# A change to a kernel

A Trainium2 kernel in raw Bass. Each change is traced through the code before it is run; then its result is given, and at the end why.

## The inputs

From the reference program:

~~~python
kernel_name = 'mk_gnn_resnorm_d1_gnn_r8_1375a5'
_drawn_inputs = setup_inputs
def setup_inputs(seed: int=0):
    np.random.seed(seed)
    _w = jnp.asarray
    def _rec_inputs():
        import jax
        import jax.numpy as jnp
        _gk = jax.random.key(seed)
        x = -0.000202 + 1 * jax.random.normal(jax.random.fold_in(_gk, 1), (6250, 128), jnp.float32)
        _s = jax.random.randint(jax.random.fold_in(_gk, 2), (50000,), 0, 6250, jnp.int32)
        _d = jax.random.randint(jax.random.fold_in(_gk, 3), (50000,), 0, 6250, jnp.int32)
        _loop = jnp.arange(6250, dtype=jnp.int32)
        src = jnp.concatenate([_s, _d, _loop])
        dst = jnp.concatenate([_d, _s, _loop])
        _o = jnp.argsort(dst, stable=True)
        src = src[_o]
        dst = dst[_o]
        edge_type_40 = jax.random.randint(jax.random.fold_in(_gk, 13), (106250,), 0, 40, jnp.int32)
        return (x, src, dst, edge_type_40)
    x, src, dst, edge_type_40 = _rec_inputs()
    def _L0_gnn_setup():
        import jax, jax.numpy as jnp
        import numpy as np
        N, E, D, R = (6250, 200000, 128, 40)
        DIFFUSION_STEPS = 1
        key = jax.random.key(seed)
        ks = jax.random.split(key, 8)
        return {'h': jax.random.normal(ks[0], (N, D), dtype=jnp.float32), 'rFeatures': jax.random.normal(ks[1], (R, D), dtype=jnp.float32), 'relation_weights': jax.random.normal(ks[2], (R, D, D), dtype=jnp.float32) * (1.0 / np.sqrt(D)), 'loop_weight': jax.random.normal(ks[3], (D, D), dtype=jnp.float32) * (1.0 / np.sqrt(D)), 'norm': jax.random.uniform(ks[4], (N, 1), dtype=jnp.float32), 'edge_src': jax.random.randint(ks[5], (E,), 0, N, dtype=jnp.int32), 'edge_dst': jax.random.randint(ks[6], (E,), 0, N, dtype=jnp.int32), 'edge_type': jax.random.randint(ks[7], (E,), 0, R, dtype=jnp.int32)}
    _L0_gnn_all = _L0_gnn_setup()
    _L0_gnn_in = {k: v for k, v in _L0_gnn_all.items() if k in ('rFeatures', 'relation_weights', 'loop_weight')}
    del _L0_gnn_all
    return {'x': x, 'src': src, 'dst': dst, 'edge_type_40': edge_type_40, 'L0_gnn_rFeatures': _L0_gnn_in['rFeatures'], 'L0_gnn_relation_weights': _L0_gnn_in['relation_weights'], 'L0_gnn_loop_weight': _L0_gnn_in['loop_weight']}
def setup_inputs(seed=0):
    import zlib
    import numpy as np
    out = dict(_drawn_inputs(seed))
    spreads = {}
    factors = {}
    for name, (base, spread) in spreads.items():
        noise = np.random.default_rng([zlib.crc32(name.encode()), seed]).standard_normal(out[name].shape)
        drawn = base * np.exp(spread * noise) if base else spread * noise
        out[name] = jnp.asarray(drawn.astype(out[name].dtype))
    for name, factor in factors.items():
        out[name] = (out[name] * factor).astype(out[name].dtype)
    return out
~~~

## The kernel

This version passes the check below. Parts that the changes do not touch are left out, as marked.

~~~python
from contextlib import ExitStack
import concourse.bass as bass
from concourse import mybir
ALU = mybir.AluOpType
AX = mybir.AxisListType
F32 = mybir.dt.float32
BF16 = mybir.dt.bfloat16
FP16 = mybir.dt.float16
I32 = mybir.dt.int32
P = 128
N, E, D, R = 6250, 106250, 128, 40
EPS = 1e-05
BLOCK = P
BLOCKS = -(-N // BLOCK)
LAST_ROWS = N - (BLOCKS - 1) * BLOCK
TPB = 17
TILES = BLOCKS * TPB
FULL = E // P
REST = E - FULL * P
assert TILES * P >= E
WIN = 12
COLS = R + 1
SEGS = 4
SEG = BLOCK + WIN
AHEAD = 3
COLS_T = TILES + AHEAD
POS = 20
HALF = 9
HALVES = [range(0, HALF), range(HALF, TPB)]
SUMS_FROM = 2
SUMS_TO = 15
LN_STEPS = 10
G_NODES = 448
G_CHUNKS = BLOCKS * BLOCK // G_NODES
G_RELS = 4
G_GROUPS = R // G_RELS
G_SETUP = 2
G_STEPS = 3 + R + 3 * G_CHUNKS
assert G_CHUNKS * G_NODES == BLOCKS * BLOCK and G_GROUPS * G_RELS == R
ROWS = 50
XP = N // ROWS
CHUNK = 10
CHUNKS = ROWS // CHUNK
PARTS = 3
def bank_of(k):
    return 4 if k == TPB - 1 else k % 4
def tiles_back(k):
    return TPB if k == TPB - 1 else 4 if k >= 4 else 5
def build(nc, x, src_main, src_rest, dst_main, dst_rest, type_main, type_rest, r_features, relation_w, loop_w, out):
    with ExitStack() as ctx:
        def sb(name, shape, dt):
            return ctx.enter_context(nc.sbuf_tensor(name, shape, dt))
        def psum(name, shape, dt=F32):
            return ctx.enter_context(nc.psum_tensor(name, shape, dt))
        def sem(name):
            return ctx.enter_context(nc.semaphore(name))
        x_parts = nc.dram_tensor("x_parts", [N, PARTS * D], BF16, kind="Internal").ap()
        w = sb("w", [P, COLS, D], F32)
        loop = sb("loop", [P, D], F32)
        ident = sb("ident", [P, P], F32)
        ones = sb("ones", [P, P], F32)
        src = sb("src", [P, COLS_T], I32)
        dst = sb("dst", [P, COLS_T], I32)
        typ = sb("typ", [P, COLS_T], I32)
        dst_f = sb("dst_f", [P, COLS_T], F32)
        typ_f = sb("typ_f", [P, COLS_T], F32)
        rel_f = sb("rel_f", [P, COLS_T], F32)
        key_f = sb("key_f", [P, COLS_T], F32)
        seg_i = sb("seg_i", [1, COLS_T], I32)
        off_i = sb("off_i", [1, COLS_T], I32)
        pos = sb("pos", [1, BLOCKS, POS], I32)
        iota = sb("iota", [P, R * WIN], FP16)
        iota_i = sb("iota_i", [P, R * WIN], I32)
        ring = sb("ring", [P, COLS, SEGS * SEG], F32)
        flat = ring[:].rearrange("p r n -> p (r n)")
        x_all = flat[0:XP, 0:ROWS * D]
        x_rem = flat[0:XP, ROWS * D:2 * ROWS * D]
        parts_all = flat[0:XP, 2 * ROWS * D:2 * ROWS * D + ROWS * D * PARTS // 2].bitcast(BF16).rearrange(
            "p (n c d) -> p n c d", c=PARTS, d=D)
        zeros = sb("zeros", [P, COLS, WIN], F32)
        blk_i = sb("blk_i", [1, TILES], I32)
        gap = sb("gap", [1, TILES], F32)
        worst = sb("worst", [P, 8], F32)
        broken = sb("broken", [P, 8], F32)
        broken_sum = sb("broken_sum", [1, 1], F32)
        general = sb("general", [1, 4], I32)
        g_at = [0]
        def piece(cols):
            g_at[0] += cols
            return flat[:, g_at[0] - cols:g_at[0]]
        g_agg, g_cnt = piece(BLOCKS * BLOCK), piece(BLOCKS * BLOCK)
        g_rows, g_rows_t, g_msg, g_type = (piece(P) for _ in range(4))
        g_hot, g_mask, g_from = piece(G_NODES), piece(R), piece(G_CHUNKS)
        idx = [sb(f"idx{h}", [P, len(HALVES[h])], I32) for h in range(2)]
        rows = sb("rows", [P, TPB, PARTS, D], BF16)
        hot = sb("hot", [P, TPB, R * WIN], BF16)
        hot_node = sb("hot_node", [P, TPB, WIN], BF16)
        hot_type = sb("hot_type", [P, TPB, P], BF16)
        agg_sb = sb("agg_sb", [P, BLOCK], F32)
# ... lines 100 to 126 left out
        iota_done = sem("iota_done")
        const_done = sem("const_done")
        split_act = sem("split_act")
        split_dve = sem("split_dve")
        parts_stored = sem("parts_stored")
        meta = sem("meta")
        lo_spread = sem("lo_spread")
        pos_ready = sem("pos_ready")
# ... lines 135 to 144 left out
        g_parts = sem("g_parts")
        idx_loaded = [sem(f"idx_loaded{h}") for h in range(2)]
        gathered = [sem(f"gathered{k}") for k in range(TPB)]
        hot_ready = sem("hot_ready")
        tile_done = sem("tile_done")
        copied = sem("copied")
        added = sem("added")
        merged = sem("merged")
        cleared = sem("cleared")
        sums_done = sem("sums_done")
        agg_ready = sem("agg_ready")
# ... lines 156 to 160 left out
        def at_least(eng, s, v):
            if not isinstance(v, int) or v > 0:
                eng.wait_ge(s, v)
        def known(i, low):
            return not isinstance(i, int) or i >= low
        def seg_start(eng, block):
            if isinstance(block, int):
                return block % SEGS * SEG
            return eng.snap((block % SEGS) * SEG, min_val=0, max_val=(SEGS - 1) * SEG)
        def positions(eng, regs, i):
            eng.load(regs, pos[0:1, i, 0:TPB] if isinstance(i, int) else pos[:].rearrange("p b k -> p (b k)")[
                0:1, bass.ds(i * POS, TPB)])
            return [eng.snap(r, min_val=0, max_val=SEGS * SEG - WIN - 1) for r in regs]
# ... lines 174 to 187 left out
        def column(t):
            return slice(t, t + 1) if isinstance(t, int) else bass.ds(t, 1)
# ... lines 190 to 199 left out
        def _(sp):
# ... lines 201 to 203 left out
            for c in range(CHUNKS):
                n = slice(c * CHUNK, (c + 1) * CHUNK)
                sp.dma_start(x_all.rearrange("p (n d) -> p n d", d=D)[:, n], x_v[:, n]).then_inc(x_loaded[c], 16)
                if c == 0:
                    sp.wait_ge(padded, 1)
                    for t, rest in ((src, src_rest), (dst, dst_rest), (typ, type_rest)):
                        sp.dma_start(t[0:REST, FULL:FULL + 1], rest).then_inc(edges_loaded, 16)
            sp.dma_start(w[:, 0:R, :], relation_w.rearrange("r d f -> d r f")).then_inc(w_loaded, 16)
            sp.wait_ge(const_done, 1)
            sp.dma_start(w[0:R, R, :], r_features).then_inc(w_loaded, 16)
            sp.dma_start(loop[:], loop_w).then_inc(w_loaded, 16)
            sp.dma_start(x_blk[:], x[0:P, :]).then_inc(x_blk_loaded, 16)
            parts_v = x_parts.rearrange("(p n) c -> p n c", n=ROWS)
            for c in range(CHUNKS):
                n = slice(c * CHUNK, (c + 1) * CHUNK)
                sp.wait_ge(split_dve, 2 * (c + 1))
                sp.dma_start(parts_v[:, n], parts_all[:, n].rearrange("p n c d -> p n (c d)")).then_inc(
                    parts_stored, 16)
            sp.wait_ge(edges_loaded, 6 * 16)
            def load_indices(i):
                for h, ks in enumerate(HALVES):
                    if known(i, 1):
                        for k in ks:
                            sp.wait_ge(gathered[k], i * 16)
                    t = i * TPB + ks[0]
                    sp.dma_start(idx[h][:], src[:, t:t + len(ks)] if isinstance(i, int) else src[
                        :, bass.ds(t, len(ks))]).then_inc(idx_loaded[h], 16)
            def in_order():
                load_indices(0)
                with sp.Fori(1, BLOCKS) as i:
                    load_indices(i)
# ... lines 235 to 240 left out
        def _(pool):
            nc.gpsimd.memset(src[:, FULL:], 0)
            nc.gpsimd.memset(typ[:, FULL:], 0)
            nc.gpsimd.memset(dst[:, FULL:], N).then_inc(padded, 1)
            nc.gpsimd.memset(w[:, R, :], 0.0)
            nc.gpsimd.memset(ones[:], 1.0)
            nc.gpsimd.memset(ident[:], 0.0).then_inc(const_done, 1)
            nc.gpsimd.iota(iota_i[:], pattern=[[1, R * WIN]], base=0, channel_multiplier=0)
            nc.gpsimd.iota(blk_i[:], pattern=[[1, BLOCKS], [0, TPB]], base=0, channel_multiplier=0).then_inc(iota_done, 1)
            pool.wait_ge(const_done, 1)
            nc.gpsimd.affine_select(out=ident[:], in_=ident[:], compare_op=ALU.not_equal, fill=1.0, base=0,
                                    pattern=[[-1, P]], channel_multiplier=1).then_inc(const_done, 1)
            used = [pool.alloc_register(f"used{n}") for n in range(2)]
            pool.wait_ge(parts_stored, CHUNKS * 16)
            def gathers(i):
                for h, ks in enumerate(HALVES):
                    pool.wait_ge(idx_loaded[h], (i + 1) * 16)
                    for k in ks:
                        if known(i, 1):
                            now, then = used[k % 2], used[(k + 1) % 2]
                            pool.wait_ge(tile_done, now)
                            pool.reg_add(then, now, 1)
                        pool.indirect_dma_start(
                            rows[:, k].rearrange("p c d -> p (c d)"), None, x_parts,
                            bass.IndirectOffsetOnAxis(ap=idx[h][:, k - ks[0]:k - ks[0] + 1], axis=0),
                        ).then_inc(gathered[k], 16)
            def in_order():
                gathers(0)
                pool.reg_mov(used[TPB % 2], 1)
                with pool.Fori(1, BLOCKS) as i:
                    pool.reg_mov(used[0], used[TPB % 2])
                    gathers(i)
# ... lines 273 to 287 left out
        def _(act):
            for c in range(CHUNKS):
                n = slice(c * CHUNK, (c + 1) * CHUNK)
                m = slice(c * CHUNK * D, (c + 1) * CHUNK * D)
                act.wait_ge(x_loaded[c], 16)
                nc.scalar.copy(parts_all[:, n, 0, :], x_all[:, m].rearrange("p (n d) -> p n d", d=D)).then_inc(
                    split_act, 1)
                act.wait_ge(split_dve, 2 * c + 1)
                nc.scalar.copy(parts_all[:, n, 1, :], x_rem[:, m].rearrange("p (n d) -> p n d", d=D)).then_inc(
                    split_act, 1)
            regs = [act.alloc_register(f"act_pos{k}") for k in range(TPB)]
            def step(i, tiles, sums, fin):
                if tiles:
                    if isinstance(i, int):
                        act.wait_ge(pos_ready, 1)
                    start = positions(act, regs, i)
                for k in range(TPB):
                    if tiles:
                        t = i * TPB + k
                        if k == 0:
                            if isinstance(i, int) and i == 0:
                                act.wait_ge(ring_zero, 1)
                            if known(i, 3):
                                act.wait_ge(cleared, i - 2)
                        act.wait_ge(tile_done, t + 1)
                        at_least(act, copied, t)
                        nc.scalar.copy(ring[:, :, bass.ds(start[k] + 1, WIN - 1)],
                                       win_ps[bank_of(k)][:, :, 1:WIN]).then_inc(copied, 1)
                    if sums and k == 8:
                        c = i - 2
                        if known(i, 3):
                            act.wait_ge(merged, i - 2)
                        at_least(act, fin_done, c)
                        if not tiles or not known(i, 3):
                            act.wait_ge(copied, min(i, BLOCKS) * TPB)
                            act.wait_ge(added, min(i, BLOCKS) * TPB)
                        s = seg_start(act, c)
                        nc.scalar.copy(cnt_sb[:], ring[:, R, bass.ds(s, BLOCK)] if not isinstance(s, int) else
                                       ring[:, R, s:s + BLOCK]).then_inc(agg_ready, 1)
                    if sums and k == TPB - 1:
                        act.wait_ge(sums_done, i - 1)
                        nc.scalar.copy(agg_sb[:], agg_ps[:]).then_inc(agg_ready, 1)
                    if fin:
                        c = i - 3
                        if k == 5:
                            act.wait_ge(ln, c * LN_STEPS + 1)
                            nc.scalar.sqrt(deg_root[:], deg[:]).then_inc(rooted, 1)
                        if k == 10 and known_less(i, BLOCKS + 2):
                            act.wait_ge(ln, c * LN_STEPS + 4)
                            nxt = x[(c + 1) * P:min((c + 2) * P, N), :] if isinstance(c, int) else x[
                                bass.ds((c + 1) * P, P), :]
                            act.dma_start(x_blk[0:nxt.shape[0], :], nxt).then_inc(x_blk_loaded, 16)
                        if k == 12:
                            act.wait_ge(ln, c * LN_STEPS + 8)
                            nc.scalar.sqrt(var_root[:], var_eps[:]).then_inc(rooted, 1)
                        if k == 16:
                            act.wait_ge(ln, (c + 1) * LN_STEPS)
                            to = out[c * P:min((c + 1) * P, N), :] if isinstance(c, int) else out[bass.ds(c * P, P), :]
                            act.dma_start(to, out_sb[0:to.shape[0], :]).then_inc(stored, 16)
# ... lines 347 to 359 left out
            def in_general():
                g_tiles(g_turn)(act)
                g_finish(act, g_finish_step)
# ... lines 363 to 365 left out
        def _(dve):
            done = [0]
            def chain(ins):
                done[0] += 1
                ins.then_inc(meta, 1)
                dve.wait_ge(meta, done[0])
            nc.vector.memset(zeros[:], 0.0)
            dve.wait_ge(iota_done, 1)
            nc.vector.tensor_copy(iota[:], iota_i[:])
            dve.wait_ge(edges_loaded, 6 * 16)
            nc.vector.tensor_copy(typ_f[:], typ[:])
            chain(nc.vector.tensor_copy(dst_f[:], dst[:]))
            dve.wait_ge(lo_spread, 1)
            half = COLS_T // 2
            for b in range(2):
                c = slice(b * half, (b + 1) * half)
                ins = nc.vector.tensor_tensor(rel_f[:, c], dst_f[:, c], lo_ps[b][:, 0:half], ALU.subtract)
            chain(ins)
            first = half - 1
            nc.vector.tensor_tensor(key_f[:, 0:first], dst_f[:, 0:first], lo_ps[0][:, 1:half], ALU.subtract)
            chain(nc.vector.tensor_tensor(key_f[:, first:TILES], dst_f[:, first:TILES],
                                          lo_ps[1][:, 0:TILES - first], ALU.subtract))
            chain(nc.vector.memset(worst[:], 0.0))
            nc.vector.tensor_reduce(worst[:, 0:1], rel_f[:, 0:TILES], AX.X, ALU.max)
            nc.vector.tensor_reduce(worst[:, 1:2], rel_f[:, 0:TILES], AX.X, ALU.min)
            nc.vector.tensor_reduce(worst[:, 2:3], key_f[:, 0:TILES], AX.X, ALU.max)
            chain(nc.vector.tensor_tensor(gap[:], dst_f[0:1, 1:TILES + 1], dst_f[0:1, 0:TILES], ALU.subtract))
            nc.vector.tensor_reduce(worst[0:1, 3:4], gap[:], AX.X, ALU.max)
            nc.vector.tensor_copy(worst[0:1, 4:5], dst_f[0:1, 0:1])
            chain(nc.vector.tensor_scalar(seg_i[:], dst[0:1, :], 7, None, ALU.arith_shift_right))
            chain(nc.vector.tensor_tensor(gap[:], seg_i[:, 0:TILES], blk_i[:], ALU.subtract))
            nc.vector.tensor_reduce(worst[0:1, 5:6], gap[:], AX.X, ALU.max)
            chain(nc.vector.tensor_reduce(worst[0:1, 6:7], gap[:], AX.X, ALU.min))
            for n, (op, limit) in enumerate(((ALU.is_gt, WIN - 1), (ALU.is_lt, 0), (ALU.is_gt, 0), (ALU.is_gt, WIN - 1),
                                             (ALU.is_gt, WIN - 1), (ALU.is_gt, 1), (ALU.is_lt, -1), (ALU.is_gt, 0))):
                ins = nc.vector.tensor_scalar(broken[:, n:n + 1], worst[:, n:n + 1], float(limit), None, op)
# ... lines 402 to 404 left out
            nc.vector.tensor_copy(general[0:1, 0:1], broken_sum[:]).then_inc(path_known, 1)
            chain(nc.vector.scalar_tensor_tensor(out=key_f[:], in0=typ_f[:], scalar=float(WIN), in1=rel_f[:],
                                                 op0=ALU.mult, op1=ALU.add))
            chain(nc.vector.tensor_scalar(seg_i[:], dst[0:1, :], 7, SEGS - 1, ALU.arith_shift_right, ALU.bitwise_and))
            chain(nc.vector.tensor_scalar(off_i[:], dst[0:1, :], BLOCK - 1, None, ALU.bitwise_and))
            nc.vector.scalar_tensor_tensor(
                out=pos[:, :, 0:TPB], in0=seg_i[:, 0:TILES].rearrange("p (b k) -> p b k", k=TPB), scalar=float(SEG),
                in1=off_i[:, 0:TILES].rearrange("p (b k) -> p b k", k=TPB), op0=ALU.mult, op1=ALU.add,
            ).then_inc(pos_ready, 1)
            for c in range(CHUNKS):
                n = slice(c * CHUNK, (c + 1) * CHUNK)
                xv, rv = (a[:, c * CHUNK * D:(c + 1) * CHUNK * D].rearrange("p (n d) -> p n d", d=D)
                          for a in (x_all, x_rem))
                dve.wait_ge(split_act, 2 * c + 1)
                nc.vector.tensor_tensor(rv, xv, parts_all[:, n, 0, :], ALU.subtract).then_inc(split_dve, 1)
                dve.wait_ge(split_act, 2 * c + 2)
                nc.vector.tensor_tensor(parts_all[:, n, 2, :], rv, parts_all[:, n, 1, :], ALU.subtract).then_inc(
                    split_dve, 1)
            regs = [dve.alloc_register(f"dve_pos{k}") for k in range(TPB)]
            def one_hots(t, slot):
                at = slice(t, t + 1) if isinstance(t, int) else bass.ds(t, 1)
                if not isinstance(t, int) or t >= TPB:
                    dve.wait_ge(tile_done, t - TPB + 1)
                nc.vector.tensor_scalar(hot[:, slot], iota[:], key_f[:, at], None, ALU.is_equal)
                nc.vector.tensor_scalar(hot_node[:, slot], iota[:, 0:WIN], rel_f[:, at], None, ALU.is_equal)
                nc.vector.tensor_scalar(hot_type[:, slot], iota[:, 0:P], typ_f[:, at], None, ALU.is_equal).then_inc(
                    hot_ready, 1)
            def finish(c, k):
                if k == 3:
                    dve.wait_ge(fin_done, c + 1)
                    nc.vector.tensor_scalar(deg[:], fin_ps[:, D:D + 1], 1.0, None, ALU.max).then_inc(ln, 1)
                if k == 6:
                    dve.wait_ge(rooted, 2 * c + 1)
                    nc.vector.reciprocal(norm[:], deg_root[:]).then_inc(ln, 1)
                if k == 7:
                    dve.wait_ge(ln, c * LN_STEPS + 2)
                    nc.vector.tensor_scalar(h_sb[:], fin_ps[:, 0:D], norm[:], 0.0, ALU.mult, ALU.max).then_inc(ln, 1)
                if k == 8:
                    dve.wait_ge(ln, c * LN_STEPS + 3)
                    dve.wait_ge(x_blk_loaded, (c + 1) * 16)
                    nc.vector.tensor_tensor(y_sb[:], h_sb[:], x_blk[:], ALU.add).then_inc(ln, 1)
                if k == 9:
                    dve.wait_ge(ln, c * LN_STEPS + 4)
                    nc.vector.reduce_sum(y_sum[:], y_sb[:], AX.X).then_inc(ln, 1)
                    dve.wait_ge(ln, c * LN_STEPS + 5)
                    nc.vector.tensor_scalar(mean[:], y_sum[:], 1.0 / D, None, ALU.mult).then_inc(ln, 1)
                if k == 10:
                    dve.wait_ge(ln, c * LN_STEPS + 6)
                    nc.vector.tensor_scalar(y_mid[:], y_sb[:], mean[:], None, ALU.subtract).then_inc(ln, 1)
                if k == 11:
                    dve.wait_ge(ln, c * LN_STEPS + 7)
                    nc.vector.tensor_tensor_reduce(out=y_sq[:], in0=y_mid[:], in1=y_mid[:], scale=1.0 / D, scalar=EPS,
                                                   op0=ALU.mult, op1=ALU.add, accum_out=var_eps[:]).then_inc(ln, 1)
                if k == 13:
                    dve.wait_ge(rooted, 2 * c + 2)
                    nc.vector.reciprocal(rstd[:], var_root[:]).then_inc(ln, 1)
                if k == 14:
                    dve.wait_ge(ln, c * LN_STEPS + 9)
                    at_least(dve, stored, c * 16)
                    nc.vector.tensor_scalar(out_sb[:], y_mid[:], rstd[:], None, ALU.mult).then_inc(ln, 1)
            def step(i, tiles, sums, fin):
                c = i - 3
                if sums and known(i, 3):
                    last = i * TPB if tiles else BLOCKS * TPB
                    dve.wait_ge(copied, last)
                    dve.wait_ge(added, last)
                    head, tail = seg_start(dve, i - 2), seg_start(dve, i - 3)
                    nc.vector.tensor_tensor(
                        ring[:, :, bass.ds(head, WIN)], ring[:, :, bass.ds(head, WIN)],
                        ring[:, :, bass.ds(tail + BLOCK, WIN)], ALU.add).then_inc(merged, 1)
                    if tiles:
                        dve.wait_ge(merged, i - 2)
                        dve.wait_ge(sums_done, i - 2)
                        dve.wait_ge(agg_ready, 2 * (i - 2))
                        nc.vector.tensor_copy(ring[:, :, bass.ds(tail, WIN)], zeros[:])
                        nc.vector.tensor_copy(ring[:, :, bass.ds(tail + BLOCK, WIN)], zeros[:]).then_inc(cleared, 1)
                if tiles:
                    start = positions(dve, regs, i)
                for k in range(TPB):
                    if tiles:
                        t = i * TPB + k
                        one_hots(t + AHEAD, (k + AHEAD) % TPB)
                        dve.wait_ge(copied, t + 1)
                        at_least(dve, added, t)
                        if k == 0 and known(i, 3):
                            dve.wait_ge(cleared, i - 2)
                        a = ring[:, :, bass.ds(start[k], 1)]
                        nc.vector.tensor_tensor(a, a, win_ps[bank_of(k)][:, :, 0:1], ALU.add).then_inc(added, 1)
                    if fin:
                        finish(c, k)
            def in_order():
                dve.wait_ge(parts_stored, CHUNKS * 16)
                for s in range(SEGS):
                    nc.vector.tensor_copy(ring[:, :, s * SEG:s * SEG + WIN], zeros[:])
                    ins = nc.vector.tensor_copy(ring[:, :, s * SEG + BLOCK:(s + 1) * SEG], zeros[:])
                ins.then_inc(ring_zero, 1)
                dve.wait_ge(ring_zero, 1)
                dve.wait_ge(pos_ready, 1)
                for t in range(AHEAD):
                    one_hots(t, t)
                run(dve, step)
            def g_tile(t):
                n = [t * G_STEPS + G_SETUP]
# ... lines 508 to 529 left out
                    then(nc.vector.tensor_tensor(g_cnt[:, at], g_cnt[:, at], g_cnt_ps, ALU.add))
            def in_general():
                dve.wait_ge(parts_stored, CHUNKS * 16)
                nc.vector.memset(g_agg, 0.0).then_inc(g_step, 1)
                nc.vector.memset(g_cnt, 0.0).then_inc(g_step, 1)
                dve.wait_ge(g_step, G_SETUP)
                g_tiles(g_tile)(dve)
# ... lines 537 to 539 left out
        def _(pe):
# ... lines 541 to 546 left out
            ins.then_inc(lo_spread, 1)
            pe.wait_ge(broken_done, 1)
            nc.tensor.matmul(broken_ps, ones[:, 0:1], broken[:], start=True, stop=True).then_inc(broken_summed, 1)
            pe.wait_ge(w_loaded, 3 * 16)
            def tile(i, k):
                t = i * TPB + k
                pe.wait_ge(gathered[k], (i + 1) * 16)
                pe.wait_ge(hot_ready, t + 1)
                free = t - tiles_back(k) + 1
                at_least(pe, copied, free)
                at_least(pe, added, free)
                ps = win_ps[bank_of(k)][:].rearrange("p r n -> p (r n)")
                for part in range(PARTS):
                    nc.tensor.matmul(ps[:, 0:R * WIN], rows[:, k, part, :], hot[:, k], start=(part == 0),
                                     stop=(part == PARTS - 1))
                nc.tensor.matmul(ps[:, R * WIN:], hot_type[:, k], hot_node[:, k], start=False, stop=True,
                                 skip_group_check=True).then_inc(tile_done, 1)
            def relations(i, rs, seg):
                for r in rs:
# ... lines 566 to 570 left out
            def step(i, tiles, sums, fin):
                if sums:
                    seg = seg_start(pe, i - 2)
                for k in range(TPB):
                    if tiles:
                        tile(i, k)
                    if fin and k == 1:
                        c = i - 3
                        pe.wait_ge(agg_ready, 2 * (c + 1))
                        at_least(pe, ln, (c - 1) * LN_STEPS + 3)
                        nc.tensor.matmul(fin_ps[:, D:D + 1], cnt_sb[:], ones[:, 0:1], start=True, stop=True)
                        nc.tensor.matmul(fin_ps[:, 0:D], agg_sb[:], ident[:], start=True, stop=False)
                        nc.tensor.matmul(fin_ps[:, 0:D], agg_sb[:], loop[:], start=False, stop=True).then_inc(fin_done, 1)
                    if sums and SUMS_FROM <= k < SUMS_TO:
                        if k == SUMS_FROM:
                            if known(i, 3):
                                pe.wait_ge(merged, i - 2)
                            else:
                                pe.wait_ge(copied, i * TPB)
                                pe.wait_ge(added, i * TPB)
                            at_least(pe, agg_ready, 2 * (i - 2))
                        j = k - SUMS_FROM
                        relations(i, range(COLS * j // slots, COLS * (j + 1) // slots), seg)
            def g_tile(t):
                pe.wait_ge(g_gathered, (t + 1) * 16)
                nc.tensor.transpose(g_turn_ps, g_rows, ident[:]).then_inc(g_turned, 1)
                pe.wait_ge(g_copied, t + 1)
                for j in range(G_GROUPS):
                    at_least(pe, g_step, t * G_STEPS + G_SETUP + 3 + j * G_RELS)
                    nc.tensor.matmul(g_prod_ps[:].rearrange("p r f -> p (r f)"), g_rows_t,
                                     w[:, j * G_RELS:(j + 1) * G_RELS, :].rearrange("p r f -> p (r f)"),
                                     start=True, stop=True).then_inc(g_products, 1)
                for q in range(G_CHUNKS):
                    pe.wait_ge(g_step, t * G_STEPS + G_SETUP + 3 + R + 3 * q + 1)
                    nc.tensor.matmul(g_agg_ps, g_msg, g_hot, start=True, stop=True)
                    nc.tensor.matmul(g_cnt_ps, g_type, g_hot, start=True, stop=True).then_inc(g_parts, 1)
# ... lines 607 to 613 left out
            def in_general():
                g_tiles(g_tile)(pe)
                g_finish(pe, g_finish_step)
            path(pe, lambda: run(pe, step), in_general)
def run(eng, step):
    for i in range(4):
        step(i, True, i >= 2, i >= 3)
    with eng.Fori(4, BLOCKS) as i:
        step(i, True, True, True)
    for i in range(BLOCKS, BLOCKS + 3):
        step(i, False, i < BLOCKS + 2, True)
_OUT = (N, D)
def kernel(x, src, dst, edge_type_40, L0_gnn_rFeatures, L0_gnn_relation_weights, L0_gnn_loop_weight):
# ... lines 627 to 638 left out
    args = [nc.dram_tensor(k, a.shape, mybir.dt.from_np(a.dtype), kind="ExternalInput").ap() for k, a in arrays.items()]
    out = nc.dram_tensor("out", _OUT, F32, kind="ExternalOutput").ap()
# ... lines 641 to 644 left out
~~~

## The check

Each version is built for the chip and then run in the instruction-level simulator with its race detector on. The run must end, and the outputs must be finite and agree with the reference within bounds. A version can fail by a data race, a semaphore race, a deadlock, NaN or inf, wrong values, a read of memory that it has not written, or a refusal by the build. The simulator fills memory that was never written with NaN and refuses most reads of bytes that still belong to an earlier tile.

## Change 1, to the kernel above

~~~diff
--- before.py
+++ after.py
@@ -7,6 +7,8 @@
 BF16 = mybir.dt.bfloat16
 FP16 = mybir.dt.float16
 I32 = mybir.dt.int32
+I16 = mybir.dt.int16
+F32R = mybir.dt.float32r
 P = 128
 N, E, D, R = 6250, 106250, 128, 40
 EPS = 1e-05
@@ -20,15 +22,16 @@
 assert TILES * P >= E
 WIN = 12
 COLS = R + 1
-SEGS = 4
+SEGS = 5
 SEG = BLOCK + WIN
-AHEAD = 3
-COLS_T = TILES + AHEAD
-POS = 20
+AHEAD = 5
+COLS_T = TILES + TPB
+POS = 24
+HOTS = 9
 HALF = 9
 HALVES = [range(0, HALF), range(HALF, TPB)]
-SUMS_FROM = 2
-SUMS_TO = 15
+SUMS_FROM = 4
+SUMS_TO = 16
 LN_STEPS = 10
 G_NODES = 448
 G_CHUNKS = BLOCKS * BLOCK // G_NODES
@@ -41,11 +44,13 @@
 XP = N // ROWS
 CHUNK = 10
 CHUNKS = ROWS // CHUNK
-PARTS = 3
+PARTS = 2
 def bank_of(k):
     return 4 if k == TPB - 1 else k % 4
 def tiles_back(k):
     return TPB if k == TPB - 1 else 4 if k >= 4 else 5
+def hot_of(k):
+    return HOTS - 1 if k == TPB - 1 else k % (HOTS - 1)
 def build(nc, x, src_main, src_rest, dst_main, dst_rest, type_main, type_rest, r_features, relation_w, loop_w, out):
     with ExitStack() as ctx:
         def sb(name, shape, dt):
@@ -54,46 +59,49 @@
             return ctx.enter_context(nc.psum_tensor(name, shape, dt))
         def sem(name):
             return ctx.enter_context(nc.semaphore(name))
-        x_parts = nc.dram_tensor("x_parts", [N, PARTS * D], BF16, kind="Internal").ap()
+        x_parts = nc.dram_tensor("x_parts", [N, PARTS * D], F32, kind="Internal").ap()
         w = sb("w", [P, COLS, D], F32)
         loop = sb("loop", [P, D], F32)
         ident = sb("ident", [P, P], F32)
         ones = sb("ones", [P, P], F32)
         src = sb("src", [P, COLS_T], I32)
-        dst = sb("dst", [P, COLS_T], I32)
-        typ = sb("typ", [P, COLS_T], I32)
         dst_f = sb("dst_f", [P, COLS_T], F32)
         typ_f = sb("typ_f", [P, COLS_T], F32)
         rel_f = sb("rel_f", [P, COLS_T], F32)
         key_f = sb("key_f", [P, COLS_T], F32)
-        seg_i = sb("seg_i", [1, COLS_T], I32)
-        off_i = sb("off_i", [1, COLS_T], I32)
-        pos = sb("pos", [1, BLOCKS, POS], I32)
+        pos = sb("pos", [1, BLOCKS, POS], I16)
         iota = sb("iota", [P, R * WIN], FP16)
-        iota_i = sb("iota_i", [P, R * WIN], I32)
         ring = sb("ring", [P, COLS, SEGS * SEG], F32)
         flat = ring[:].rearrange("p r n -> p (r n)")
-        x_all = flat[0:XP, 0:ROWS * D]
-        x_rem = flat[0:XP, ROWS * D:2 * ROWS * D]
-        parts_all = flat[0:XP, 2 * ROWS * D:2 * ROWS * D + ROWS * D * PARTS // 2].bitcast(BF16).rearrange(
-            "p (n c d) -> p n c d", c=PARTS, d=D)
+        def pieces():
+            at = 0
+            while True:
+                cols = yield (flat[:, at - cols:at] if at else None)
+                at += cols
+        def in_ring():
+            made = pieces()
+            next(made)
+            return made.send
+        piece = in_ring()
+        x_all = piece(ROWS * D)[0:XP]
+        parts_all = piece(ROWS * PARTS * D)[0:XP].bitcast(F32R).rearrange("p (n c d) -> p n c d", c=PARTS, d=D)
+        dst, typ = (piece(COLS_T).bitcast(I32) for _ in range(2))
+        seg_i, off_i = (piece(COLS_T)[0:1].bitcast(I32) for _ in range(2))
+        gap = piece(TILES)[0:1]
+        blk_i = piece(TILES)[0:1].bitcast(I32)
+        iota_i = piece(R * WIN).bitcast(I32)
         zeros = sb("zeros", [P, COLS, WIN], F32)
-        blk_i = sb("blk_i", [1, TILES], I32)
-        gap = sb("gap", [1, TILES], F32)
         worst = sb("worst", [P, 8], F32)
         broken = sb("broken", [P, 8], F32)
         broken_sum = sb("broken_sum", [1, 1], F32)
         general = sb("general", [1, 4], I32)
-        g_at = [0]
-        def piece(cols):
-            g_at[0] += cols
-            return flat[:, g_at[0] - cols:g_at[0]]
+        piece = in_ring()
         g_agg, g_cnt = piece(BLOCKS * BLOCK), piece(BLOCKS * BLOCK)
         g_rows, g_rows_t, g_msg, g_type = (piece(P) for _ in range(4))
         g_hot, g_mask, g_from = piece(G_NODES), piece(R), piece(G_CHUNKS)
         idx = [sb(f"idx{h}", [P, len(HALVES[h])], I32) for h in range(2)]
-        rows = sb("rows", [P, TPB, PARTS, D], BF16)
-        hot = sb("hot", [P, TPB, R * WIN], BF16)
+        rows = sb("rows", [P, TPB, PARTS, D], F32R)
+        hot = sb("hot", [P, HOTS, R * WIN], F32R)
         hot_node = sb("hot_node", [P, TPB, WIN], BF16)
         hot_type = sb("hot_type", [P, TPB, P], BF16)
         agg_sb = sb("agg_sb", [P, BLOCK], F32)
@@ -145,6 +153,7 @@
         g_parts = sem("g_parts")
         idx_loaded = [sem(f"idx_loaded{h}") for h in range(2)]
         gathered = [sem(f"gathered{k}") for k in range(TPB)]
+        types_ready = sem("types_ready")
         hot_ready = sem("hot_ready")
         tile_done = sem("tile_done")
         copied = sem("copied")
@@ -208,17 +217,17 @@
                     sp.wait_ge(padded, 1)
                     for t, rest in ((src, src_rest), (dst, dst_rest), (typ, type_rest)):
                         sp.dma_start(t[0:REST, FULL:FULL + 1], rest).then_inc(edges_loaded, 16)
+            parts_v = x_parts.rearrange("(p n) c -> p n c", n=ROWS)
+            for c in range(CHUNKS):
+                n = slice(c * CHUNK, (c + 1) * CHUNK)
+                sp.wait_ge(split_dve, c + 1)
+                sp.dma_start(parts_v[:, n], parts_all[:, n].rearrange("p n c d -> p n (c d)").bitcast(F32)).then_inc(
+                    parts_stored, 16)
             sp.dma_start(w[:, 0:R, :], relation_w.rearrange("r d f -> d r f")).then_inc(w_loaded, 16)
             sp.wait_ge(const_done, 1)
             sp.dma_start(w[0:R, R, :], r_features).then_inc(w_loaded, 16)
             sp.dma_start(loop[:], loop_w).then_inc(w_loaded, 16)
             sp.dma_start(x_blk[:], x[0:P, :]).then_inc(x_blk_loaded, 16)
-            parts_v = x_parts.rearrange("(p n) c -> p n c", n=ROWS)
-            for c in range(CHUNKS):
-                n = slice(c * CHUNK, (c + 1) * CHUNK)
-                sp.wait_ge(split_dve, 2 * (c + 1))
-                sp.dma_start(parts_v[:, n], parts_all[:, n].rearrange("p n c d -> p n (c d)")).then_inc(
-                    parts_stored, 16)
             sp.wait_ge(edges_loaded, 6 * 16)
             def load_indices(i):
                 for h, ks in enumerate(HALVES):
@@ -245,8 +254,8 @@
             nc.gpsimd.memset(w[:, R, :], 0.0)
             nc.gpsimd.memset(ones[:], 1.0)
             nc.gpsimd.memset(ident[:], 0.0).then_inc(const_done, 1)
-            nc.gpsimd.iota(iota_i[:], pattern=[[1, R * WIN]], base=0, channel_multiplier=0)
-            nc.gpsimd.iota(blk_i[:], pattern=[[1, BLOCKS], [0, TPB]], base=0, channel_multiplier=0).then_inc(iota_done, 1)
+            nc.gpsimd.iota(iota_i, pattern=[[1, R * WIN]], base=0, channel_multiplier=0)
+            nc.gpsimd.iota(blk_i, pattern=[[1, BLOCKS], [0, TPB]], base=0, channel_multiplier=0).then_inc(iota_done, 1)
             pool.wait_ge(const_done, 1)
             nc.gpsimd.affine_select(out=ident[:], in_=ident[:], compare_op=ALU.not_equal, fill=1.0, base=0,
                                     pattern=[[-1, P]], channel_multiplier=1).then_inc(const_done, 1)
@@ -261,7 +270,7 @@
                             pool.wait_ge(tile_done, now)
                             pool.reg_add(then, now, 1)
                         pool.indirect_dma_start(
-                            rows[:, k].rearrange("p c d -> p (c d)"), None, x_parts,
+                            rows[:, k].rearrange("p c d -> p (c d)").bitcast(F32), None, x_parts,
                             bass.IndirectOffsetOnAxis(ap=idx[h][:, k - ks[0]:k - ks[0] + 1], axis=0),
                         ).then_inc(gathered[k], 16)
             def in_order():
@@ -292,9 +301,6 @@
                 act.wait_ge(x_loaded[c], 16)
                 nc.scalar.copy(parts_all[:, n, 0, :], x_all[:, m].rearrange("p (n d) -> p n d", d=D)).then_inc(
                     split_act, 1)
-                act.wait_ge(split_dve, 2 * c + 1)
-                nc.scalar.copy(parts_all[:, n, 1, :], x_rem[:, m].rearrange("p (n d) -> p n d", d=D)).then_inc(
-                    split_act, 1)
             regs = [act.alloc_register(f"act_pos{k}") for k in range(TPB)]
             def step(i, tiles, sums, fin):
                 if tiles:
@@ -307,8 +313,8 @@
                         if k == 0:
                             if isinstance(i, int) and i == 0:
                                 act.wait_ge(ring_zero, 1)
-                            if known(i, 3):
-                                act.wait_ge(cleared, i - 2)
+                            if known(i, 4):
+                                act.wait_ge(cleared, i - 3)
                         act.wait_ge(tile_done, t + 1)
                         at_least(act, copied, t)
                         nc.scalar.copy(ring[:, :, bass.ds(start[k] + 1, WIN - 1)],
@@ -371,16 +377,22 @@
                 dve.wait_ge(meta, done[0])
             nc.vector.memset(zeros[:], 0.0)
             dve.wait_ge(iota_done, 1)
-            nc.vector.tensor_copy(iota[:], iota_i[:])
+            nc.vector.tensor_copy(iota[:], iota_i)
             dve.wait_ge(edges_loaded, 6 * 16)
-            nc.vector.tensor_copy(typ_f[:], typ[:])
-            chain(nc.vector.tensor_copy(dst_f[:], dst[:]))
+            nc.vector.tensor_copy(typ_f[:], typ)
+            chain(nc.vector.tensor_copy(dst_f[:], dst))
             dve.wait_ge(lo_spread, 1)
             half = COLS_T // 2
             for b in range(2):
                 c = slice(b * half, (b + 1) * half)
                 ins = nc.vector.tensor_tensor(rel_f[:, c], dst_f[:, c], lo_ps[b][:, 0:half], ALU.subtract)
             chain(ins)
+            for c in range(CHUNKS):
+                n = slice(c * CHUNK, (c + 1) * CHUNK)
+                dve.wait_ge(split_act, c + 1)
+                nc.vector.tensor_tensor(
+                    parts_all[:, n, 1, :], x_all[:, c * CHUNK * D:(c + 1) * CHUNK * D].rearrange("p (n d) -> p n d", d=D),
+                    parts_all[:, n, 0, :].bitcast(F32), ALU.subtract).then_inc(split_dve, 1)
             first = half - 1
             nc.vector.tensor_tensor(key_f[:, 0:first], dst_f[:, 0:first], lo_ps[0][:, 1:half], ALU.subtract)
             chain(nc.vector.tensor_tensor(key_f[:, first:TILES], dst_f[:, first:TILES],
@@ -389,13 +401,13 @@
             nc.vector.tensor_reduce(worst[:, 0:1], rel_f[:, 0:TILES], AX.X, ALU.max)
             nc.vector.tensor_reduce(worst[:, 1:2], rel_f[:, 0:TILES], AX.X, ALU.min)
             nc.vector.tensor_reduce(worst[:, 2:3], key_f[:, 0:TILES], AX.X, ALU.max)
-            chain(nc.vector.tensor_tensor(gap[:], dst_f[0:1, 1:TILES + 1], dst_f[0:1, 0:TILES], ALU.subtract))
-            nc.vector.tensor_reduce(worst[0:1, 3:4], gap[:], AX.X, ALU.max)
+            chain(nc.vector.tensor_tensor(gap, dst_f[0:1, 1:TILES + 1], dst_f[0:1, 0:TILES], ALU.subtract))
+            nc.vector.tensor_reduce(worst[0:1, 3:4], gap, AX.X, ALU.max)
             nc.vector.tensor_copy(worst[0:1, 4:5], dst_f[0:1, 0:1])
             chain(nc.vector.tensor_scalar(seg_i[:], dst[0:1, :], 7, None, ALU.arith_shift_right))
-            chain(nc.vector.tensor_tensor(gap[:], seg_i[:, 0:TILES], blk_i[:], ALU.subtract))
-            nc.vector.tensor_reduce(worst[0:1, 5:6], gap[:], AX.X, ALU.max)
-            chain(nc.vector.tensor_reduce(worst[0:1, 6:7], gap[:], AX.X, ALU.min))
+            chain(nc.vector.tensor_tensor(gap, seg_i[:, 0:TILES], blk_i, ALU.subtract))
+            nc.vector.tensor_reduce(worst[0:1, 5:6], gap, AX.X, ALU.max)
+            chain(nc.vector.tensor_reduce(worst[0:1, 6:7], gap, AX.X, ALU.min))
             for n, (op, limit) in enumerate(((ALU.is_gt, WIN - 1), (ALU.is_lt, 0), (ALU.is_gt, 0), (ALU.is_gt, WIN - 1),
                                              (ALU.is_gt, WIN - 1), (ALU.is_gt, 1), (ALU.is_lt, -1), (ALU.is_gt, 0))):
                 ins = nc.vector.tensor_scalar(broken[:, n:n + 1], worst[:, n:n + 1], float(limit), None, op)
@@ -411,24 +423,21 @@
                 out=pos[:, :, 0:TPB], in0=seg_i[:, 0:TILES].rearrange("p (b k) -> p b k", k=TPB), scalar=float(SEG),
                 in1=off_i[:, 0:TILES].rearrange("p (b k) -> p b k", k=TPB), op0=ALU.mult, op1=ALU.add,
             ).then_inc(pos_ready, 1)
-            for c in range(CHUNKS):
-                n = slice(c * CHUNK, (c + 1) * CHUNK)
-                xv, rv = (a[:, c * CHUNK * D:(c + 1) * CHUNK * D].rearrange("p (n d) -> p n d", d=D)
-                          for a in (x_all, x_rem))
-                dve.wait_ge(split_act, 2 * c + 1)
-                nc.vector.tensor_tensor(rv, xv, parts_all[:, n, 0, :], ALU.subtract).then_inc(split_dve, 1)
-                dve.wait_ge(split_act, 2 * c + 2)
-                nc.vector.tensor_tensor(parts_all[:, n, 2, :], rv, parts_all[:, n, 1, :], ALU.subtract).then_inc(
-                    split_dve, 1)
             regs = [dve.alloc_register(f"dve_pos{k}") for k in range(TPB)]
-            def one_hots(t, slot):
-                at = slice(t, t + 1) if isinstance(t, int) else bass.ds(t, 1)
-                if not isinstance(t, int) or t >= TPB:
-                    dve.wait_ge(tile_done, t - TPB + 1)
-                nc.vector.tensor_scalar(hot[:, slot], iota[:], key_f[:, at], None, ALU.is_equal)
-                nc.vector.tensor_scalar(hot_node[:, slot], iota[:, 0:WIN], rel_f[:, at], None, ALU.is_equal)
-                nc.vector.tensor_scalar(hot_type[:, slot], iota[:, 0:P], typ_f[:, at], None, ALU.is_equal).then_inc(
+            def one_hot(t, buffer):
+                nc.vector.tensor_scalar(hot[:, buffer], iota[:], key_f[:, column(t)], None, ALU.is_equal).then_inc(
                     hot_ready, 1)
+            def one_hot_types(i, h):
+                ks, t = HALVES[h], i * TPB + HALVES[h][0]
+                n = len(ks)
+                ts = slice(t, t + n) if isinstance(t, int) else bass.ds(t, n)
+                at = slice(ks[0], ks[0] + n)
+                nc.vector.tensor_tensor(
+                    hot_node[:, at], iota[:, 0:WIN].unsqueeze(1).to_broadcast([P, n, WIN]),
+                    rel_f[:, ts].unsqueeze(2).to_broadcast([P, n, WIN]), ALU.is_equal)
+                nc.vector.tensor_tensor(
+                    hot_type[:, at, 0:R], iota[:, 0:R].unsqueeze(1).to_broadcast([P, n, R]),
+                    typ_f[:, ts].unsqueeze(2).to_broadcast([P, n, R]), ALU.is_equal).then_inc(types_ready, 1)
             def finish(c, k):
                 if k == 3:
                     dve.wait_ge(fin_done, c + 1)
@@ -462,32 +471,41 @@
                     dve.wait_ge(ln, c * LN_STEPS + 9)
                     at_least(dve, stored, c * 16)
                     nc.vector.tensor_scalar(out_sb[:], y_mid[:], rstd[:], None, ALU.mult).then_inc(ln, 1)
+            def merge(i, tiles):
+                dve.wait_ge(added, i * TPB if tiles else BLOCKS * TPB)
+                if not tiles:
+                    dve.wait_ge(copied, BLOCKS * TPB)
+                head, tail = seg_start(dve, i - 2), seg_start(dve, i - 3)
+                nc.vector.tensor_tensor(
+                    ring[:, :, bass.ds(head, WIN)], ring[:, :, bass.ds(head, WIN)],
+                    ring[:, :, bass.ds(tail + BLOCK, WIN)], ALU.add).then_inc(merged, 1)
+            def clear(i):
+                dve.wait_ge(merged, i - 2)
+                dve.wait_ge(sums_done, i - 2)
+                dve.wait_ge(agg_ready, 2 * (i - 2))
+                old = seg_start(dve, i - 3)
+                nc.vector.tensor_copy(ring[:, :, bass.ds(old, WIN)], zeros[:])
+                nc.vector.tensor_copy(ring[:, :, bass.ds(old + BLOCK, WIN)], zeros[:]).then_inc(cleared, 1)
             def step(i, tiles, sums, fin):
                 c = i - 3
-                if sums and known(i, 3):
-                    last = i * TPB if tiles else BLOCKS * TPB
-                    dve.wait_ge(copied, last)
-                    dve.wait_ge(added, last)
-                    head, tail = seg_start(dve, i - 2), seg_start(dve, i - 3)
-                    nc.vector.tensor_tensor(
-                        ring[:, :, bass.ds(head, WIN)], ring[:, :, bass.ds(head, WIN)],
-                        ring[:, :, bass.ds(tail + BLOCK, WIN)], ALU.add).then_inc(merged, 1)
-                    if tiles:
-                        dve.wait_ge(merged, i - 2)
-                        dve.wait_ge(sums_done, i - 2)
-                        dve.wait_ge(agg_ready, 2 * (i - 2))
-                        nc.vector.tensor_copy(ring[:, :, bass.ds(tail, WIN)], zeros[:])
-                        nc.vector.tensor_copy(ring[:, :, bass.ds(tail + BLOCK, WIN)], zeros[:]).then_inc(cleared, 1)
                 if tiles:
                     start = positions(dve, regs, i)
                 for k in range(TPB):
+                    if sums and known(i, 3) and k == 1:
+                        merge(i, tiles)
                     if tiles:
                         t = i * TPB + k
-                        one_hots(t + AHEAD, (k + AHEAD) % TPB)
+                        if k == 4:
+                            one_hot_types(i, 1)
+                        if k == 8 and known(i, 3):
+                            clear(i)
+                        if k == 13:
+                            one_hot_types(i + 1, 0)
+                        one_hot(t + AHEAD, hot_of((k + AHEAD) % TPB))
                         dve.wait_ge(copied, t + 1)
                         at_least(dve, added, t)
-                        if k == 0 and known(i, 3):
-                            dve.wait_ge(cleared, i - 2)
+                        if k == 0 and known(i, 4):
+                            dve.wait_ge(cleared, i - 3)
                         a = ring[:, :, bass.ds(start[k], 1)]
                         nc.vector.tensor_tensor(a, a, win_ps[bank_of(k)][:, :, 0:1], ALU.add).then_inc(added, 1)
                     if fin:
@@ -500,8 +518,10 @@
                 ins.then_inc(ring_zero, 1)
                 dve.wait_ge(ring_zero, 1)
                 dve.wait_ge(pos_ready, 1)
+                nc.vector.memset(hot_type[:, :, R:], 0.0)
+                one_hot_types(0, 0)
                 for t in range(AHEAD):
-                    one_hots(t, t)
+                    one_hot(t, hot_of(t))
                 run(dve, step)
             def g_tile(t):
                 n = [t * G_STEPS + G_SETUP]
@@ -551,13 +571,13 @@
             def tile(i, k):
                 t = i * TPB + k
                 pe.wait_ge(gathered[k], (i + 1) * 16)
+                if k in (0, HALF):
+                    pe.wait_ge(types_ready, 2 * i + 1 + k // HALF)
                 pe.wait_ge(hot_ready, t + 1)
-                free = t - tiles_back(k) + 1
-                at_least(pe, copied, free)
-                at_least(pe, added, free)
+                at_least(pe, added, t - tiles_back(k) + 1)
                 ps = win_ps[bank_of(k)][:].rearrange("p r n -> p (r n)")
                 for part in range(PARTS):
-                    nc.tensor.matmul(ps[:, 0:R * WIN], rows[:, k, part, :], hot[:, k], start=(part == 0),
+                    nc.tensor.matmul(ps[:, 0:R * WIN], rows[:, k, part, :], hot[:, hot_of(k)], start=(part == 0),
                                      stop=(part == PARTS - 1))
                 nc.tensor.matmul(ps[:, R * WIN:], hot_type[:, k], hot_node[:, k], start=False, stop=True,
                                  skip_group_check=True).then_inc(tile_done, 1)
@@ -574,7 +594,7 @@
                 for k in range(TPB):
                     if tiles:
                         tile(i, k)
-                    if fin and k == 1:
+                    if fin and k == 2:
                         c = i - 3
                         pe.wait_ge(agg_ready, 2 * (c + 1))
                         at_least(pe, ln, (c - 1) * LN_STEPS + 3)
@@ -586,7 +606,6 @@
                             if known(i, 3):
                                 pe.wait_ge(merged, i - 2)
                             else:
-                                pe.wait_ge(copied, i * TPB)
                                 pe.wait_ge(added, i * TPB)
                             at_least(pe, agg_ready, 2 * (i - 2))
                         j = k - SUMS_FROM
~~~

### Trace

1. The diff, in its order.
- Constants: `SEGS` 4→5, `AHEAD` 3→5, `COLS_T` 836→850, `POS` 24, `HOTS` 9, the sums slots move to k = 4..15, `PARTS` 3→2, and `hot_of` is new.
- Buffers: `x_parts`, `rows` and `hot` become 4-byte. `pos` becomes I16. `dst`, `typ`, `seg_i`, `off_i`, `gap`, `blk_i` and `iota_i` move into `ring`.
- A new semaphore `types_ready` is added.
- SP: the `x_parts` stores move before the weight loads and wait `split_dve` at c+1.
- Pool: AP forms and a bitcast gather destination.
- ACT: one split copy per chunk; the `cleared` wait becomes `i - 3` from block 4.
- DVE: the split moves earlier. `one_hots` becomes `one_hot` plus `one_hot_types`. `merge` goes to k == 1 and `clear` to k == 8.
- PE: `copied` waits dropped, `types_ready` waits added, and the final matmuls move to k == 2.

2. Space. `ring` 41·700·4 = 114800 bytes, `w` 20992, `rows` 17408, `hot` 17280, `hot_type` 4352, five `COLS_T` tensors 17000, and `pos`, `iota`, `zeros`, `hot_node`, `loop`, `ident` and `ones` about 7200. That is near 199100 bytes. The printed small [128,128] tiles add a few KiB. The Trainium skill's SBUF page gives about 208 KiB usable (212992 bytes), so no overflow shows; some declarations are left out.

3. Setup pieces in `ring`: 6400 + 12800 + 4·850 + 2·833 + 480 = 24746 words, under 28700. Does zeroing the segment edges destroy live setup data? `in_order` waits `parts_stored` for all 5 chunks. The readers of `dst`, `seg_i` and `off_i` are printed on DVE ahead of the zeroing. No live reader remains in the printed lines.

4. Split and store. ACT writes part 0 and increments `split_act`. DVE waits c+1, writes part 1 and increments `split_dve`. SP waits c+1 and stores. For c = 0 and c = 4 the counts are 1 and 5, each matched. The DVE split sits behind `lo_spread`, whose PE lines are partly left out. The printed `w_loaded` wait on PE comes after that increment, so moving the weight loads closes no printed cycle.

5. `hot` has nine buffers and no `tile_done` wait. At tile t the buffer of tile t+5 is written. Its previous user is at least 8 tiles earlier, so at most t−3. In the previous iteration DVE waited `copied >= t`, which ACT gives only after `tile_done >= t`. Tile t−3 is finished. Buffer 8 repeats every 17 tiles. The reuse is ordered.

6. `types_ready`: the prologue gives 1, block 0 k = 4 gives 2, k = 13 gives 3. PE asks 1 at (0,0), 2 at (0,9), 3 at (1,0). For i = 48 the last call reads columns 833..841 of 850. At k = 4 slots 9..16 of the previous block are done, and at k = 13 slots 0..8 of this block are done. Columns `R:` of `hot_type` are set by the memset before the first increment. Counts and bytes match.

7. PE's removed `copied` waits. DVE waits `copied >= t+1` before the add that makes `added` t+1. Hence `added >= n` carries `copied >= n`, and the bank reuse stays ordered.

8. Segment addressing. Two parties compute a segment. Readers use `seg_start`: `block % SEGS * SEG`, now block % 5 times 140. Writers take `start` from `pos`, built from `seg_i`. The line that makes it is untouched by the diff:
`nc.vector.tensor_scalar(seg_i[:], dst[0:1, :], 7, SEGS - 1, ALU.arith_shift_right, ALU.bitwise_and)`.
With `SEGS` = 4 the mask is 3 and equals modulo 4. With 5 the mask is 4, one bit. Blocks 0..3 give 0, blocks 4..7 give 4, blocks 8..11 give 0. `pos` therefore puts tiles starting in blocks 0, 1, 2 and 3 all at 0 + offset, while the readers expect 0, 140, 280 and 420.

9. Does something later repair it? `pos` is `seg_i*SEG + off_i`, and `positions` only loads and snaps it, with maximum 687. The checks into `worst` use the earlier, unmasked `seg_i`, so they see nothing wrong and do not turn this case to the general path. Nothing printed repairs it.

10. Trip i = 2, first sums. PE has `seg = seg_start(pe, 0)` = 0. After `tile(2, 4)` it waits `added >= 34` and runs `relations` over segment 0, columns 0..127 (body partly left out, but `seg` is what it gets). Tile (2,4) is t = 38. ACT waits `tile_done >= 39`, `copied >= 38`, then writes `ring[:, :, start+1 : start+12]` with start = (0 + offset) near 30. That lies inside the columns PE reads. ACT's copy waits on nothing that PE's relations increment: `cleared` is asked only from i = 4, and in this trip `sums_done` only by ACT at k = 16. PE's wait `added >= 34` covers tiles 0..33, not 38. So the write and the reads have no order.

11. Would other tiles of the trip conflict too? Tiles 39..49 of block 2 also write segment 0 while relation groups j = 1..11 read it, and DVE's one-column adds do as well. With the intended modulo-5 address, block 2 would write at 280 and nothing would meet PE's range 0..127. The overlap is caused by the mask and does not depend on a rare schedule.

12. Further consequences. Block 1 overwrites columns of block 0 in segment 0 before the sums. At i = 3 the sums read segment 1, columns 140..267, whose interior no tile wrote. Row `R` of it lies at flat index 28140 and above, past the 24746 words of setup, so the copy into `cnt_sb` would read words that nothing has written. The reads of segment 1 are later than trip i = 2.

13. `merge` and `clear` under correct addresses: at i = 4 merge touches segments 2 and 1 while block 4 writes segment 4 and possibly the tail of segment 3's neighbour. `clear` then frees segment 1 at k = 8, and block 6 is the next writer, after `cleared >= 3`. The five-segment schedule itself is consistent; only the mask is not.

14. Operands. The fp16-to-float32r compare, float32r matmul operands, and 2-byte `pos` loaded to registers are new. The Trainium skill does not say whether a register load takes 2 bytes; no verdict rests on it.

15. Weighing. The earliest fault in execution order is the unordered overlap in `ring` between ACT/DVE tile writes of block 2 and PE's relation reads of block 0, certain from the printed mask. Wrong sums, and in trip 3 reads of words never written, follow. The forecast is a data race.

Verdict before the run: it fails with a data race (chance of passing: 4 in 100).

### Result

The version failed with a data race.

~~~text
RaceCondition: Single-core race (core 0)
WRITE(ring) without proper synchronization with prior op READ(ring) which is DVE instruction #38, but this WRITE is only synchronized with DVE instructions through #37.
Prior Instruction I-1618 : DVE TensorScalarPtr wait:S[meta]>=12 out=[dt.int16@pos_set:[[1176, 1], [24, 49], [1, 17]]] in=[dt.int32@ring_set+20900:[[28700, 1], [1, 833]], 140, dt.int32@ring_set+21750:[[28700, 1], [1, 833]]] op0=AluOpType.mult reverse0=False op1=AluOpType.add reverse1=False apply_transpose=False is_tensor_scalar_addr=False is_scalar_tensor_tensor=True is_tensor_tensor_scan=False negate_second_output=False  update:S[pos_ready]++1
Current Instruction I-1624 : DVE TensorCopy wait:S[parts_stored]>=80 out=[dt.float32@ring_set:[[28700, 128], [700, 41], [1, 12]]] in=[dt.float32@zeros_set:[[492, 128], [1, 492]]] 
~~~

## Trying a fix

The read is the `pos` instruction, DVE #38: its inputs start at ring words 20900 (`seg_i`) and 21750 (`off_i`). The write is the first zeroing copy of `in_order`, 12 words at every 700. Its rows 30 and 31 start at 21000 and 21700, inside `seg_i`; row 32 starts at 22400, inside `off_i`. The copy waits `parts_stored` only; #38 increments `pos_ready`, awaited after the loop. Program order alone does not order this write after the completion of #38's read. The change brought this by placing both pieces in `ring`. The wait must precede the zeroing. `in_general` clears words 0 to 12543, so it misses them.

Step 8's mask is a second fault: `SEGS - 1` is no modulo for five segments. For blocks 0 to 48, `(block * 13) >> 6` equals block // 5, so subtracting five times it gives the readers' segment.

~~~diff
--- before.py
+++ after.py
@@ -418,5 +418,9 @@
             chain(nc.vector.scalar_tensor_tensor(out=key_f[:], in0=typ_f[:], scalar=float(WIN), in1=rel_f[:],
                                                  op0=ALU.mult, op1=ALU.add))
-            chain(nc.vector.tensor_scalar(seg_i[:], dst[0:1, :], 7, SEGS - 1, ALU.arith_shift_right, ALU.bitwise_and))
+            chain(nc.vector.tensor_scalar(seg_i[:], dst[0:1, :], 7, None, ALU.arith_shift_right))
+            chain(nc.vector.tensor_scalar(off_i[:], seg_i[:], 13.0, None, ALU.mult))
+            chain(nc.vector.tensor_scalar(off_i[:], off_i[:], 6, None, ALU.arith_shift_right))
+            chain(nc.vector.scalar_tensor_tensor(out=seg_i[:], in0=off_i[:], scalar=-float(SEGS), in1=seg_i[:],
+                                                 op0=ALU.mult, op1=ALU.add))
             chain(nc.vector.tensor_scalar(off_i[:], dst[0:1, :], BLOCK - 1, None, ALU.bitwise_and))
             nc.vector.scalar_tensor_tensor(
@@ -513,4 +517,5 @@
             def in_order():
                 dve.wait_ge(parts_stored, CHUNKS * 16)
+                dve.wait_ge(pos_ready, 1)
                 for s in range(SEGS):
                     nc.vector.tensor_copy(ring[:, :, s * SEG:s * SEG + WIN], zeros[:])
@@ -518,5 +523,4 @@
                 ins.then_inc(ring_zero, 1)
                 dve.wait_ge(ring_zero, 1)
-                dve.wait_ge(pos_ready, 1)
                 nc.vector.memset(hot_type[:, :, R:], 0.0)
                 one_hot_types(0, 0)
~~~

`pos_ready` now orders #38 before every zeroing copy, and its increment stands earlier on DVE, so the wait cannot deadlock. The segment arithmetic stays in small exact integers and every step is chained; block 48 gives 624 >> 6 = 9 and segment 3. Three more `meta` increments come after the path decision. Open risks are a left-out wait on `meta`, the 16-bit register loads, and the accuracy of two float32r parts, which the first race hid. A pass is more likely than not. Chance of passing: 70 in 100.

The patched version passed the check.

The pass confirms both hunks together: no race is reported and the outputs agree. It does not show which failure the mask alone would give; that hunk was not run alone, and the patched version was not run on a chip. The early `pos_ready` wait cures the race: the zeroing now follows #38's completion. It gives up only a possible overlap of the two. All five segments stay, and the check asks for no other mending.

## Why change 1 failed

The rule that decides the case is the check's: on DVE, program order does not order a write after an earlier read; a wait that covers that read, or an explicit drain, must stand between them, the wait on the read's own increment or on one that follows it, such as that of a later DVE compute instruction. The message counts in this way: "only synchronized with DVE instructions through #37". In the kernel before the change, `seg_i` and `off_i` were SBUF tensors of their own, so the zeroing of `ring` could not meet them, and the split increments also followed this instruction, so the wait on `parts_stored` covered it. The change moved the pieces into `ring` and the split ahead of #38, so that wait no longer covers the read.

The Trainium skill's Vector engine page measures stale same-engine reads after writes. The case here is a write after a read, and no run here shows whether a chip would overwrite unread words, so on a chip the added wait may do no more than satisfy the check. Separately, the mask with `SEGS - 1` = 4 would likely give wrong results on a chip (not run).

The trace in hindsight. The outcome was reached by a wrong cause. The deciding place was step 3, which closed on issue order: "No live reader remains in the printed lines." DVE #38 still counts as reading `seg_i` and `off_i` when the zeroing starts.

Step 15 is false in "The earliest fault in execution order is the unordered overlap" of block 2 with PE; the zeroing comes before any tile.

The mask arithmetic of step 8 holds, but the race and the reads of unwritten words forecast from it were not seen in any run: the patched version mended the mask together with the wait. Step 10 leaned partly on the left-out body of `relations`. The pass of the patched version settles for the check that setup pieces may be reused behind the wait, and that the 2-byte `pos` loads, left open in step 14, work there.

To carry over. When scratch tensors are moved into a buffer that is later overwritten, list the last reader of each and check that a wait which covers that reader, or for a reader on the same engine an explicit drain, precedes the first overwrite, even when both run on DVE. The wait may be on the reader's own increment or on one ordered after it. When instructions are moved, check again which readers an existing wait still covers.
